# A change to a kernel

A Trainium2 kernel in raw Bass. Each change is traced through the code before it is run; then its result is given, and at the end why.

## The inputs

From the reference program:

~~~python
kernel_name = 'mk_audio_tower_d2_tok_aud1d768_r4_823f70'
~~~

The reference program's inputs, by name, type and shape:

~~~text
x: float32 [16, 40000]
L0_tok_mel_filters: float32 [40, 51]
L0_tok_dct: float32 [13, 40]
L0_tok_w_proj: float32 [13, 192]
L0_tok_b_proj: float32 [192]
L0_attn_w_qkv: float32 [192, 576]
L0_attn_w_proj: float32 [192, 192]
L0_attn_b_proj: float32 [192]
L0_ffn_Wr: float32 [192, 8]
L0_ffn_br: float32 [8]
L0_ffn_Wgu: float32 [8, 192, 384]
L0_ffn_bgu: float32 [8, 384]
L0_ffn_Wd: float32 [8, 192, 192]
L0_ffn_bd: float32 [8, 192]
L1_attn_w_qkv: float32 [576, 192]
L1_attn_b_qkv: float32 [576]
L1_attn_w_proj: float32 [192, 192]
L1_attn_b_proj: float32 [192]
L1_attn_projection: float32 [64, 16]
L1_ffn_router_w: float32 [16, 192]
L1_ffn_w1: float32 [192, 3072]
L1_ffn_w2: float32 [3072, 192]
~~~

## The kernel

This version passes the check below. Parts that the changes do not touch are left out, as marked.

~~~python
from contextlib import ExitStack
import numpy as np
import concourse.bass as bass
from concourse import mybir
F32 = mybir.dt.float32
ALU = mybir.AluOpType
ACT = mybir.ActivationFunctionType
AX = mybir.AxisListType
B = 16
P = 125
N = 2 * P
G = 2 * B
C = 192
HEADS = 12
DH = C // HEADS
VW = DH + 1
FRAME = 100
BINS = FRAME // 2 + 1
MELS = 40
MFCC = 13
TOPK = 100
E0 = 8
T0 = E0 * C // 128
E1 = 16
T1 = 24
M = 64
EPS_LN = 1e-5
EPS_LOG = 1e-6
EPS_RELU = 1e-3
ALPHA = 1.702
LIMIT = 7.0
BIG = 3.0e38
CH = 2 * N
NCH = B * N // CH
ROUNDS = (TOPK + 7) // 8
WINDOW = 16
AIM = TOPK - WINDOW // 2 - 0.5
GUESS = 0.2833 / 2.7
FULL = 1024.0
SHIFT = (WINDOW - 0.5) / 2
EDGE = (WINDOW / 2) ** 2 - ((WINDOW - 1) / 2) ** 2
SLOPE = 1.0 / (2.7 * 193.2)
FAR = 4096.0
UH = 4
UT = 2 * UH
UNITS = 3 * B
UB = 6
class Chain:
    def __init__(self, eng, sem):
        self.eng, self.sem, self.k = eng, sem, 0
    def start(self):
        self.eng.sem_clear(self.sem)
        self.k = 0
    def mark(self, ins):
        self.k += 1
        ins.then_inc(self.sem, 1)
    def settle(self):
        if self.k:
            self.wait()
    def wait(self, but=0):
        self.eng.wait_ge(self.sem, self.k - but)
    def link(self, ins):
        self.mark(ins)
        self.wait()
def ge(eng, sem, value):
    if isinstance(value, int) and value <= 0:
        return
    eng.wait_ge(sem, value)
def batches(eng, body):
    body(0, 0, True, False)
    body(1, 1, False, False)
    with eng.Fori(2, B - 2, 2) as i:
        body(i, 0, False, False)
        body(i + 1, 1, False, False)
    body(B - 2, 0, False, False)
    body(B - 1, 1, False, True)
def unit(b, g, p, k):
    n = g - k
    bb, gg, pp = b + n // 3, n % 3, (p + n // 3) % 2
    if isinstance(bb, int) and not 0 <= bb < B:
        return None
    return bb, gg, pp, 3 * bb + gg, 3 * pp + gg
def qk_slot(u):
    return u[4] % 2
n_par = qk_slot
X_AT = 40
LG_AT = 41
COMB_AT = 46
UP_AT = 47
DOWN_AT = UP_AT + 3
END_AT = UP_AT + 15
CN_AT = END_AT + 3
CX_AT = CN_AT + 1
CQ_AT = CX_AT + 1
CF_AT = CQ_AT + 2
CC_AT = CF_AT + 6
CO_AT = CC_AT + 1
CT_AT = CO_AT + 1
CP_AT = CT_AT + 1
CEND_AT = CP_AT + 1
SLOTS = 12 * (B - 1) + CEND_AT + 1
GUS, DNS = 3, 4
RING = 4
def slots():
    for T in range(SLOTS):
        yield T, T // 12, T // 4 % 3, T % 4, T // 12 % 2
def at_slot(T, offset):
    b, rest = divmod(T - offset, 12)
    return b if rest == 0 and 0 <= b < B else None
def m0_at(T, offset):
    b, t = divmod(T - offset, 12)
    return (b, t) if 0 <= b < B else None
def has(b):
    return not isinstance(b, int) or 0 <= b < B
def build(nc, d, out):
    with ExitStack() as ctx:
        def sb(name, shape):
            return ctx.enter_context(nc.sbuf_tensor(name, shape, F32))
        def sem(name):
            return ctx.enter_context(nc.semaphore(name))
        bank = [ctx.enter_context(nc.psum_tensor(f"bank{i}", [128, 512], F32)) for i in range(8)]
        pair = sb("pair", [128, 8 * N])
        w = {name: sb("w_" + name, list(ap.shape)) for name, ap in d.items()
             if name not in ("frames", "btok", "d_1", "d_2", "c_bqk", "b_g", "b_u", "b_d")}
        w["c_bqk"] = sb("w_c_bqk", [128, 8])
# ... lines 126 to 129 left out
        def phase():
            at[0] = 0
        def own(shape, area=arena):
            n = int(np.prod(shape[1:]))
            at[0] += n
            assert at[0] <= area.shape[1], (at[0], area.shape)
            v = area[0:shape[0], at[0] - n:at[0]]
            names = "abcde"[:len(shape) - 1]
            if len(names) == 1:
                return v
            sizes = {k: x for k, x in zip(names, shape[1:])}
            return v.rearrange(f"p ({' '.join(names)}) -> p {' '.join(names)}", **sizes)
# ... lines 142 to 155 left out
        hb = sb("hb", [P, 2, C])
        carrier = sb("carrier", [128, 4])
        mv = [sb(f"mv{i}", [P, G, 2]) for i in range(4)]
        std = sb("std", [P, G, 1])
# ... lines 160 to 174 left out
        T_LO, Y_LO, T_HI, Y_HI = range(4)
# ... lines 176 to 194 left out
        side = ctx.enter_context(nc.sbuf_tensor("side", [P, 2, 3 * UT], mybir.dt.int32))
        lost = ctx.enter_context(nc.sbuf_tensor("lost", [1, 1], mybir.dt.int32))
        badi = ctx.enter_context(nc.sbuf_tensor("badi", [1, 1], mybir.dt.int32))
# ... lines 198 to 203 left out
        rep = sb("rep", [P, 2, 16])
        r8 = sb("r8", [P, 2, 8])
        t8 = sb("t8", [P, 2, 8])
        dl = sb("dl", [P, 2, 16])
        el = sb("el", [P, 2, 16])
        em = sb("em", [P, 2, 16])
        den = sb("den", [P, 2, 1])
        rden = sb("rden", [P, 2, 1])
        comb = sb("comb", [P, 2, 16])
        combT = sb("combT", [16, 2, N])
        phase()
        extra = sb("extra", [128, 8 * N + 512])
        act = own([128, 2, N], extra)
        hid0 = own([128, 2, N], extra)
        xTb = own([128, 2, 2, N], extra)
        xnb = own([P, 2, 256], extra)
        rows = nc.dram_tensor("comb_rows", [2, E0, N], F32, kind="Internal").ap()
        phase()
        crows = own([1, E1 * N])
        cbcs = own([128, 2, E1, N])
        hid, gl = (pair[:, 4 * N * i:4 * N * (i + 1)].rearrange("p (a i n) -> p a i n", a=2, i=2)
                   for i in (0, 1))
        phase()
        osb = own([P, 2, 2, C], extra)
        bd2 = sb("bd2", [E0, C])
        bup1 = sb("bup1", [128, T0])
        qT = sb("qT", [128, 2, 2, N])
        bhalf = sb("bhalf", [128, 8])
        qp = sb("qp", [128, 2 * 3, N])
        kp = sb("kp", [P, 2, HEADS * M])
        xTc = sb("xTc", [128, 2, N])
        vc = sb("vc", [P, 2, HEADS, VW])
        wgu = sb("wgu", [128, GUS, 2, 2, 128])
        wdn = sb("wdn", [128, DNS, C])
        cbd = sb("cbd", [128, HEADS // 2, 2 * VW])
        loaded = {n: sem("ld_" + n) for n in ("tok", "a", "b", "c", "d")}
        consts_set, under_set = sem("consts_set"), sem("under_set")
# ... lines 241 to 259 left out
        full_step = sem("full_step")
        e_set, p_set = sem("e_set"), sem("p_set")
        pt_ps, pt_set, pv_ps = sem("pt_ps"), sem("pt_set"), sem("pv_ps")
        rsum_set = [sem("rsum_setA"), sem("rsum_setC")]
        o_set = [sem("o_setA"), sem("o_setC")]
        ot_ps = [sem("ot_psA"), sem("ot_psC")]
        ot_set = [sem("ot_setA"), sem("ot_setC")]
        proj_ps = [sem("proj_psA"), sem("proj_psC")]
        h_set = {k: sem("h_set_" + k) for k in "ABCD"}
        lg_ps = [sem("lg_ps0"), sem("lg_ps1")]
        rt_step = sem("rt_step")
        lg_read = sem("lg_read")
        dl_set = [sem("dl_set0"), sem("dl_set1")]
        el_set = [sem("el_set0"), sem("el_set1")]
        comb_set = [sem("comb_set0"), sem("comb_set1")]
        ct_ps = [sem("ct_ps0"), sem("ct_ps1")]
        ct_set = [sem("ct_set0"), sem("ct_set1")]
        row_set = [sem("row_set0"), sem("row_set1")]
        bc_set = sem("bc_set")
        wgu_set = [sem(f"wgu_set{i}") for i in range(GUS)]
        wdn_set = [sem(f"wdn_set{i}") for i in range(DNS)]
        ring_set = [sem(f"ring_set{i}") for i in range(RING)]
        up_ps = [sem("up_ps0"), sem("up_ps1")]
        gate_set, u_set, tanh_set = sem("gate_set"), sem("u_set"), sem("tanh_set")
        gc_set, act_set = sem("gc_set"), sem("act_set")
        gelu_set = sem("gelu_set")
        hid_set = [sem("hid_set0"), sem("hid_set1")]
        down_ps = [sem("down_ps0"), sem("down_ps1")]
        stored = [sem("stored_even"), sem("stored_odd")]
        cq_ps, cq_set = sem("cq_ps"), sem("cq_set")
        cv_ps, cv_set = sem("cv_ps"), sem("cv_set")
        f_ps, f_set = sem("f_ps"), sem("f_set")
        ctx_ps, ctx_set = sem("ctx_ps"), sem("ctx_set")
        co_ps = sem("co_ps")
        block = ctx.enter_context(nc.Block())
        LOADS = {
            "tok": ["dct", "wtok", "dft", "mel2"],
# ... lines 297 to 305 left out
        MO = {0: dict(ph=1, E=E0, load="b"), 1: dict(ph=3, E=E1, load="d")}
        def m1_bank(s):
            return bank[(1, 2, 3, 7)[s % 4]]
        def ring_value(b, s):
            return 64 * b + (16, 32, 64)[s // RING]
        @block.sync
        def _(sp):
            def load_up(n):
                ge(sp, up_ps[0], n + 1 - GUS)
                s = n % 12
                for i, name in enumerate(("b_g", "b_u")):
                    sp.dma_start(wgu[:, n % GUS, i, :, :],
                                 d[name][:, :, 128 * s:128 * s + 128]).then_inc(wgu_set[n % GUS], 16)
            def load_down(n):
                ge(sp, down_ps[0], n + 1 - DNS)
                sp.dma_start(wdn[:, n % DNS, :], d["b_d"][:, n % 12, :]).then_inc(wdn_set[n % DNS], 16)
            def spread_rows(b):
                dr = rows[b % 2]
                sp.wait_ge(ct_set[0], b + 1)
                ge(sp, gc_set, 12 * (b - 1))
                sp.dma_start(dr, combT[0:E0, b % 2, :]).then_inc(row_set[0], 16)
                sp.wait_ge(row_set[0], 16 * (b + 1))
                for s in range(T0):
                    n = 12 * b + s
                    ge(sp, gc_set, n + 1 - RING)
                    dst = ring[:, s % RING, :]
                    if s < E0:
                        sp.dma_start(dst, dr[s:s + 1, :].to_broadcast([128, N])).then_inc(ring_set[s % RING], 16)
                    else:
                        for lo in (0, 1):
                            e = 2 * (s - E0) + lo
                            sp.dma_start(dst[64 * lo:64 * lo + 64, :],
                                         dr[e:e + 1, :].to_broadcast([64, N])).then_inc(ring_set[s % RING], 16)
                    if n + 2 < 12 * B:
                        load_up(n + 2)
                    if n + 1 < 12 * B:
                        load_down(n + 1)
            sp.dma_start(frames, d["frames"]).then_inc(loaded["tok"], 16)
            for k in ("tok", "a", "b", "c", "d"):
                if k == "d":
                    load_up(0)
                    load_up(1)
                    load_down(0)
                    for b in range(B):
                        spread_rows(b)
                    sp.wait_ge(h_set["B"], B)
                if k == "tok":
                    sp.dma_start(mel_tok[MELS:MELS + 1, :], d["btok"]).then_inc(loaded["tok"], 16)
                for name in LOADS[k]:
                    if name == "d_1":
                        dst, of = w["d_1"], d["d_1"]
                        sp.dma_start(dst[:, 0, :], of[:, 0, :]).then_inc(loaded[k], 16)
                        for lo in (0, 1):
                            half = dst[64 * lo:64 * lo + 64, 1, :].rearrange("p (t x n) -> p t x n", x=2, n=256)
                            sp.dma_start(half[:, :, lo, :], of[0:64, 1, :].rearrange(
                                "p (t x n) -> p t x n", x=2, n=256)[:, :, lo, :]).then_inc(loaded[k], 16)
                    else:
                        sp.dma_start(w[name][:], d[name]).then_inc(loaded[k], 16)
                if k == "c":
                    bias, of = w["c_bqk"], d["c_bqk"]
                    sp.dma_start(bias[:, 0:4], of).then_inc(loaded[k], 16)
                    sp.dma_start(bias[64:128, 4:8], of[0:64, :]).then_inc(loaded[k], 16)
                    sp.dma_start(bias[0:64, 4:8], of[64:128, :]).then_inc(loaded[k], 16)
        @block.gpsimd
        def _(pool):
            pool.memset(lge, 1.0)
            pool.memset(ones_col[:], 1.0)
            pool.memset(c_log[:], EPS_LOG)
            pool.memset(c_ln[:], EPS_LN)
            pool.memset(vaug[:], 1.0)
            pool.memset(vc[:], 1.0)
            pool.memset(cbd[:], 0.0)
            pool.memset(lg[:], -BIG)
            pool.memset(carrier[0:1, 1:4], 0.0)
            pool.memset(t8[:], -BIG).then_inc(consts_set, 1)
            def spread(b, p):
                pool.wait_ge(row_set[1], (b + 1) * 16)
                ge(pool, hid_set[1], (b - 1) * 12)
                pool.tensor_tensor(carrier[0:1, 1:2], carrier[0:1, 2:3], carrier[0:1, 2:3], ALU.add)
                ins = pool.partition_broadcast(cbcs[:, p, :, :].rearrange("q e n -> q (e n)"), crows)
                ins.then_inc(bc_set, 1)
            def body(b, p, first, last):
                if first:
                    spread(0, 0)
                if not last:
                    spread(b + 1, 1 - p)
            batches(pool, body)
        @block.tensor
        def _(pe):
            ident = w["ident"]
            def two_k(dst, lhs, rhs):
                for t in (0, 1):
                    ins = pe.matmul(dst, lhs(t), rhs(t), start=t == 0, stop=t == 1)
                return ins
            def transposes(src, dst):
                for t in (0, 1):
                    for half in (0, 1):
                        ins = pe.transpose(dst[:, t * N + half * P:t * N + half * P + P],
                                           src[:, half, 128 * t:128 * t + 128], ident[0:P, 0:P])
                return ins
            def x_transpose(ph, b, p, src=None):
                pe.wait_ge(xn_set[ph], b + 1)
                transposes(xn[:, p, :, :] if src is None else src, bank[0]).then_inc(xt_ps[ph], 1)
            def token_major(dst, b, p, wt, n, src=xT):
                for half in (0, 1):
                    ins = two_k(dst[0:P, half * n:half * n + n],
                                lambda t: src[:, p, t, half * P:half * P + P],
                                lambda t: wt[:, t, :])
                return ins
# ... lines 415 to 442 left out
            def a_qk(u):
                b, g, p, n, _ = u
                pe.wait_ge(xt_set[0], b + 1)
                ge(pe, qk_set, n)
                ge(pe, bad_read, n - 5)
                for i in (0, 1):
                    ins = two_k(bank[1][:, i * N:(i + 1) * N],
                                lambda t: w["a_qk"][:, t, g, i, :],
                                lambda t: xT[:, p, t, :])
                ins.then_inc(qk_ps, 1)
            def a_v(b, p):
                pe.wait_ge(xt_set[0], min(b + 2, B))
                token_major(bank[0], b, p, w["a_v"], C).then_inc(v_ps, 1)
            def a_scores(u, s):
                n = u[3]
                if s == 0:
                    pe.wait_ge(qk_set, n + 1)
                ge(pe, s_set, UH * n + s)
                r = 32 * s
                for half in (0, 1):
                    ins = pe.matmul(bank[2][0:P, half * (N + 1):(half + 1) * (N + 1)],
                                    qk[r:r + DH, qk_slot(u), 0, half * P:half * P + P],
                                    qk[r:r + DH, qk_slot(u), 1, :], start=True, stop=True)
                ins.then_inc(s_ps, 1)
            def a_flag(n):
                pe.wait_ge(bad_set, n + 1)
                ge(pe, bad_read, n)
                pe.wait_ge(qk_set, min(n + 6, UNITS))
                pe.matmul(bank[1][0:1, 2 * N:2 * N + 1], bad[:], ones_col[0:P, :],
                          start=True, stop=True).then_inc(bad_ps, 1)
            def a_pt(u, s):
                n = u[3]
                pe.wait_ge(p_set, UH * n + s + 1)
                ge(pe, pt_set, UH * n + s)
                for kh in (0, 1):
                    for half in (0, 1):
                        ins = pe.transpose(
                            bank[3][0:P, kh * N + half * P:kh * N + half * P + P],
                            p_sb[:, s % 2, half, kh * P:kh * P + P], ident[0:P, 0:P])
                ins.then_inc(pt_ps, 1)
# ... lines 483 to 495 left out
            def o_transpose(k, b, dst):
                pe.wait_ge(o_set[k], b + 1)
                transposes(o_sb[:], dst).then_inc(ot_ps[k], 1)
            def project(k, b, dst, wp):
                pe.wait_ge(ot_set[k], b + 1)
                for half in (0, 1):
                    ins = two_k(dst[0:P, half * C:(half + 1) * C],
                                lambda t: oT[:, t, half * P:half * P + P],
                                lambda t: wp[:, t, :])
                ins.then_inc(proj_ps[k], 1)
            def a_proj(b):
                project(0, b, bank[0], w["a_p"])
            def route(m, b, p):
                E = MO[m]["E"]
                pe.wait_ge(xt_set[MO[m]["ph"]], b + 1)
                if m == 0:
                    token_major(bank[0], b, p, w["b_r"], E, xTb).then_inc(lg_ps[0], 1)
                else:
                    ge(pe, ct_set[1], b)
                    token_major(bank[4], b, p, w["d_r"], E).then_inc(lg_ps[1], 1)
            def comb_transpose(m, b, p):
                pe.wait_ge(comb_set[m], b + 1)
                E = MO[m]["E"]
                for half in (0, 1):
                    ins = pe.transpose(bank[4 * m][0:E, 64 + half * P:64 + half * P + P],
                                       comb[:, half, 0:E], ident[0:P, 0:P])
                ins.then_inc(ct_ps[m], 1)
            def m0_up(b, s):
                n = 12 * b + s
                pe.wait_ge(wgu_set[n % GUS], 32 * (n // GUS + 1))
                ge(pe, u_set, n)
                for i in (0, 1):
                    ins = two_k(bank[5][:, i * N:(i + 1) * N],
                                lambda t: wgu[:, n % GUS, i, t, :], lambda t: xTb[:, b % 2, t, :])
                ins.then_inc(up_ps[0], 1)
            def m0_down(b, s):
                D = bank[6]
                if s == 0:
                    ge(pe, h_set["B"], b)
                    pe.wait_ge(ct_set[0], b + 1)
                    for half in (0, 1):
                        pe.matmul(D[0:P, half * C:(half + 1) * C],
                                  combT[0:E0, b % 2, half * P:half * P + P], bd2[:],
                                  start=half == 0, stop=False, skip_group_check=True)
                n = 12 * b + s
                pe.wait_ge(wdn_set[n % DNS], 16 * (n // DNS + 1))
                pe.wait_ge(hid_set[0], n + 1)
                for half in (0, 1):
                    ins = pe.matmul(D[0:P, half * C:(half + 1) * C],
# ... lines 545 to 548 left out
            def c_qk(b, i):
                if i == 0:
                    pe.wait_ge(xt_set[2], b + 1)
                    ge(pe, h_set["C"], b)
                else:
                    pe.wait_ge(cq_set, 4 * b + 2)
                for tile in (0, 1):
                    at = (0, 128, C, 256)[2 * i + tile]
                    ins = two_k(bank[7][:, tile * N:(tile + 1) * N],
                                lambda t: w["c_qk"][:, t, at:at + 128], lambda t: xTc[:, t, :])
                ins.then_inc(cq_ps, 1)
            def c_v(b):
                pe.wait_ge(xt_set[2], b + 1)
                pe.wait_ge(bad_read, min(3 * b + 13, UNITS))
                for half in (0, 1):
                    ins = two_k(bank[1][0:P, half * C:half * C + C],
                                lambda t: xTc[:, t, half * P:half * P + P], lambda t: w["c_v"][:, t, :])
                ins.then_inc(cv_ps, 1)
            def c_feature(b, u):
# ... lines 568 to 571 left out
                F = bank[7]
# ... lines 573 to 587 left out
            def c_ctx(b):
                pe.wait_ge(f_set, 6 * b + 6)
                pe.wait_ge(cv_set, b + 1)
                for t in range(HEADS // 2):
                    for half in (0, 1):
                        ins = pe.matmul(bank[7][:, t * 2 * VW:(t + 1) * 2 * VW],
                                        kp[:, half, 128 * t:128 * t + 128],
                                        vc[:, half, 2 * t:2 * t + 2, :],
                                        start=half == 0, stop=half == 1)
                ins.then_inc(ctx_ps, 1)
            def c_out(b):
                pe.wait_ge(ctx_set, b + 1)
                for half in (0, 1):
                    for t in range(HEADS // 2):
                        at = (half * HEADS + 2 * t) * VW
                        ins = pe.matmul(bank[7][0:P, at:at + 2 * VW],
                                        qp[:, t, half * P:half * P + P], cbd[:, t, :],
                                        start=True, stop=True)
                ins.then_inc(co_ps, 1)
# ... lines 607 to 611 left out
            for T, i, g, s, p in slots():
                new, after, old, last = (unit(i, g, p, k) for k in (0, -1, 5, 6))
                was = (old, s - 2) if s >= 2 else (last, s + 2)
                if was[0]:
                    a_pt(*was)
# ... lines 617 to 679 left out
            def m1_up(b, p, j):
                ge(pe, gelu_set, 12 * b + 2 * j - 2)
                X, Y = (m1_bank(2 * j + x) for x in (0, 1))
                def product(U, x, i, k):
                    tile = 4 * j + 2 * x + i
                    lo = 0 if k == 0 else 64 * x
                    hi = 128 if k == 0 else lo + 64
                    return pe.matmul(U[:, i * N:(i + 1) * N], w["d_1"][lo:hi, k, 128 * tile:128 * tile + 128],
                                     xT[lo:hi, p, k, :], start=k == 0 and i == 0, stop=k == 1,
                                     skip_group_check=True)
# ... lines 690 to 696 left out
            def m1_down(b, p, s):
                D = bank[5 + p]
                if s == 0:
                    ge(pe, h_set["D"], b - 1)
                pe.wait_ge(hid_set[1], 12 * b + s + 1)
                for i in (0, 1):
                    for half in (0, 1):
                        ins = pe.matmul(D[0:P, half * C:(half + 1) * C],
                                        hid[:, s % 2, i, half * P:half * P + P], w["d_2"][:, 2 * s + i, :],
                                        start=(s == 0 and i == 0 and half == 0),
                                        stop=(s == 11 and i == 1), skip_group_check=True)
                ins.then_inc(down_ps[1], 1)
            def moe():
                pe.wait_ge(loaded["d"], n_loads["d"])
                def body(b, p, first, last):
                    if first:
                        x_transpose(3, 0, 0)
                        route(1, 0, 0)
                        comb_transpose(1, 0, 0)
                    for j in range(6):
                        m1_up(b, p, j)
                        if j == 3 and not last:
                            comb_transpose(1, b + 1, 1 - p)
                        for s in (2 * j - 2, 2 * j - 1):
                            if s >= 0:
                                m1_down(b, p, s)
                            elif not first:
                                m1_down(b - 1, 1 - p, 12 + s)
                        if not last:
                            if j == 0:
                                x_transpose(3, b + 1, 1 - p)
                            if j == 1:
                                route(1, b + 1, 1 - p)
                batches(pe, body)
                m1_down(B - 1, 1, 10)
                m1_down(B - 1, 1, 11)
            moe()
        @block.scalar
        def _(sc):
# ... lines 736 to 748 left out
            def norm_std(ph):
                sc.wait_ge(stat_set[ph], B)
                sc.activation(std[:], mv[ph][:, :, 1:2], ACT.Sqrt, bias=c_ln[0:P, :]).then_inc(std_set[ph], 1)
            def x_copy(ph, b, p, users, dst=xT):
                sc.wait_ge(xt_ps[ph], b + 1)
                for s, v in users:
                    ge(sc, s, v)
                sc.copy(dst[:, p, 0, :], bank[0][:, 0:N])
                sc.copy(dst[:, p, 1, :], bank[0][:, N:2 * N]).then_inc(xt_set[ph], 1)
            def o_copy(k, b, src):
                sc.wait_ge(ot_ps[k], b + 1)
                if k == 0:
                    ge(sc, proj_ps[1], b - 3)
                else:
                    sc.wait_ge(proj_ps[0], min(b + 4, B))
                sc.copy(oT[:, 0, :], src[:, 0:N])
                sc.copy(oT[:, 1, :], src[:, N:2 * N]).then_inc(ot_set[k], 1)
            norm_std(0)
            def a_qk(u):
                n = u[3]
                sc.wait_ge(qk_ps, n + 1)
                ge(sc, s_ps, UH * (n - 1))
                sc.copy(qk[:, qk_slot(u), 0, 0:N], bank[1][:, 0:N])
                sc.activation(qk[:, qk_slot(u), 1, 0:N], bank[1][:, N:2 * N], ACT.Copy,
                              accum_out=qk[:, qk_slot(u), 1, N:N + 1]).then_inc(qk_set, 1)
            def a_v(b, p):
                sc.wait_ge(v_ps, b + 1)
                ge(sc, pv_ps, 12 * (b - 1))
                for half in (0, 1):
                    ins = sc.copy(vaug[:, p, half, :, 0:DH],
                                  bank[0][0:P, half * C:(half + 1) * C].rearrange("p (a d) -> p a d", a=HEADS))
                ins.then_inc(v_set, 1)
            def a_s(u, s):
                n, ub = u[3:]
                if s == 0:
                    ge(sc, p_set, UH * (n - 5))
                sc.wait_ge(s_ps, UH * n + s + 1)
                sc.copy(s_sb[:, ub, 2 * s:2 * s + 2, :].rearrange("p t n -> p (t n)"),
                        bank[2][0:P, 0:2 * (N + 1)]).then_inc(s_set, 1)
# ... lines 788 to 808 left out
            def a_pt(u, s):
                n = u[3]
                sc.wait_ge(pt_ps, UH * n + s + 1)
                ge(sc, pv_ps, UH * n + s - 1)
                sc.copy(pT[:, s % 2, :, :].rearrange("p g n -> p (g n)"),
                        bank[3][0:P, 0:2 * N]).then_inc(pt_set, 1)
            def a_exp(u, s):
                n, ub = u[3:]
                ge(sc, p_set, UH * n + s - 1)
                for half in (0, 1):
                    t = 2 * s + half
                    ins = sc.activation(e_sb[:, s % 2, half, :], s_sb[:, ub, t, 0:N], ACT.Exp,
                                        bias=nmx[:, ub, t:t + 1], scale=float(DH) ** -0.5)
                ins.then_inc(e_set, 1)
            x_copy(0, 0, 0, [])
            a_qk(unit(0, 0, 0, 0))
            def ct_copy(m, b, p):
                E = MO[m]["E"]
                sc.wait_ge(ct_ps[m], b + 1)
                ge(sc, row_set[m], 16 * (b - 1))
                if m == 0:
                    ge(sc, down_ps[0], 12 * (b - 1))
                sc.copy(combT[0:E, p, :], bank[4 * m][0:E, 64:64 + N]).then_inc(ct_set[m], 1)
            def send_row(b, p):
                sc.wait_ge(ct_set[1], b + 1)
                ge(sc, bc_set, b)
                sc.dma_start(crows, combT[0:E1, p, :]).then_inc(row_set[1], 16)
            def store(b, p):
                sc.wait_ge(h_set["D"], b + 1)
                sc.dma_start(out[b], osb[:, p, :, :]).then_inc(stored[p], 16)
            def r_exp(m, b):
                E = MO[m]["E"]
                sc.wait_ge(dl_set[m], b + 1)
                sc.activation(el[:, :, 0:E], dl[:, :, 0:E], ACT.Exp).then_inc(el_set[m], 1)
            def b_std(b):
                sc.wait_ge(stat_set[1], b + 1)
                ge(sc, rstd_set[1], b)
                sc.activation(std[:, 2 * b:2 * b + 2, :], mv[1][:, 2 * b:2 * b + 2, 1:2], ACT.Sqrt,
                              bias=c_ln[0:P, :]).then_inc(std_set[1], 1)
            def c_std(b):
                sc.wait_ge(stat_set[2], b + 1)
                sc.activation(std[:, 2 * b:2 * b + 2, :], mv[2][:, 2 * b:2 * b + 2, 1:2], ACT.Sqrt,
                              bias=c_ln[0:P, :]).then_inc(std_set[2], 1)
            def c_x_copy(b):
                sc.wait_ge(xt_ps[2], b + 1)
                ge(sc, cq_ps, 2 * b)
                ge(sc, cv_ps, b)
                sc.copy(xTc[:, 0, :], bank[0][:, 0:N])
                sc.copy(xTc[:, 1, :], bank[0][:, N:2 * N]).then_inc(xt_set[2], 1)
            def c_qk(b, i):
                sc.wait_ge(cq_ps, 2 * b + i + 1)
                ge(sc, f_ps, 6 * b)
                for tile in (0, 1):
                    sc.activation(qT[:, i, tile, :], bank[7][:, tile * N:(tile + 1) * N], ACT.Identity,
                                  bias=bhalf[:, (0, 1, 2, 7)[2 * i + tile]:(1, 2, 3, 8)[2 * i + tile]],
                                  scale=float(DH) ** -0.25).then_inc(cq_set, 1)
            def c_v(b):
                sc.wait_ge(cv_ps, b + 1)
                ge(sc, ctx_ps, b)
                for half in (0, 1):
                    ins = sc.copy(vc[:, half, :, 0:DH],
                                  bank[1][0:P, half * C:(half + 1) * C].rearrange("p (a d) -> p a d", a=HEADS))
                ins.then_inc(cv_set, 1)
            def m0_tanh(b, s):
                n = 12 * b + s
                sc.wait_ge(gate_set, n + 1)
                ge(sc, act_set, n - 1)
                sc.activation(tanh[:, s % 2, :], gate[:, s % 2, :], ACT.Tanh,
                              scale=ALPHA / 2).then_inc(tanh_set, 1)
            sc.wait_ge(bhalf_set, 1)
            for T, i, g, s, p in slots():
                new, after, old, last = (unit(i, g, p, k) for k in (0, -1, 5, 6))
                if old:
                    a_exp(old, s)
# ... lines 883 to 897 left out
                if counted and s:
                    a_count(counted, k, 0)
                was = (old, s - 2) if s >= 2 else (last, s + 2)
                if was[0]:
                    a_pt(*was)
# ... lines 903 to 932 left out
            def moe():
                norm_std(3)
                def body(b, p, first, last):
                    if first:
                        x_copy(3, 0, 0, [])
                        r_exp(1, 0)
                        ct_copy(1, 0, 0)
                        send_row(0, 0)
                    for s in range(12):
                        sc.wait_ge(up_ps[1], 12 * b + s + 1)
                        ge(sc, hid_set[1], 12 * b + s - 1)
                        sc.activation(gl[:, s % 2, :, :].rearrange("p i n -> p (i n)"),
                                      m1_bank(s)[:, 0:2 * N],
                                      ACT.Gelu_apprx_tanh).then_inc(gelu_set, 1)
                        if s == 9 and not first:
                            store(b - 1, 1 - p)
                        if not last:
                            if s == 1:
                                x_copy(3, b + 1, 1 - p, [(up_ps[1], 12 * b)])
                            if s == 3:
                                r_exp(1, b + 1)
                            if s == 6:
                                ct_copy(1, b + 1, 1 - p)
                                send_row(b + 1, 1 - p)
                batches(sc, body)
            moe()
            store(B - 1, 1)
# ... lines 960 to 962 left out
        def _(dv):
# ... lines 964 to 972 left out
            def carry():
                dv.memset(carrier[0:1, 0:1], 0.0)
            def token_statistics(b):
                for half in (0, 1):
                    stats.mark(dv.bn_stats(st6[:, half, :], hb[:, half, :]))
                stats.wait()
                for half in (0, 1):
                    stats.mark(dv.bn_aggr(mvb[:, half, :], st6[:, half, :]))
                stats.wait()
                dv.tensor_copy(mv[0][:, bass.ds(2 * b, 2), :], mvb[:]).then_inc(stat_set[0], 1)
            def norm_rstd(ph):
                dv.wait_ge(std_set[ph], 1)
                dv.reciprocal(rstd[ph][:], std[:]).then_inc(rstd_set[ph], 1)
                dv.wait_ge(rstd_set[ph], 1)
            def normalise(ph, b, p):
                ge(dv, xt_ps[ph], b - 1)
                for half in (0, 1):
                    g = 2 * b + half
                    ins = dv.tensor_scalar(xn[:, p, half, 0:C], h[:, g, :], mv[ph][:, g, 0:1],
                                           rstd[ph][:, g, :], ALU.subtract, ALU.mult)
                    if ph == 3:
                        ins = dv.tensor_scalar(xn[:, p, half, C:256], h[:, g, 128:C], mv[ph][:, g, 0:1],
                                               rstd[ph][:, g, :], ALU.subtract, ALU.mult)
                ins.then_inc(xn_set[ph], 1)
            def add_experts(b):
                dv.wait_ge(down_ps[0], 12 * b + 12)
                hv = h[:, 2 * b:2 * b + 2, :].rearrange("p g c -> p (g c)")
                dv.tensor_tensor(hv, hv, bank[6][0:P, 0:2 * C], ALU.add).then_inc(h_set["B"], 1)
            def add_to_h(ph, b, acc, ready, value, hs):
                dv.wait_ge(ready, value)
                hv = h[:, 2 * b:2 * b + 2, :].rearrange("p g c -> p (g c)")
                dv.tensor_tensor(hv, hv, acc[0:P, 0:2 * C], ALU.add).then_inc(hs, 1)
                statistics(ph, b)
            def statistics(ph, b):
                stats.start()
                dv.wait_ge(h_set[" ABC"[ph]], b + 1)
                ge(dv, stat_set[ph], b)
                for half in (0, 1):
                    stats.mark(dv.bn_stats(sums[ph - 1][:, half, :], h[:, 2 * b + half, :]))
                stats.wait()
                for half in (0, 1):
                    ins = dv.bn_aggr(mv[ph][:, 2 * b + half, :], sums[ph - 1][:, half, :])
                ins.then_inc(stat_set[ph], 1)
# ... lines 1016 to 1026 left out
            dv.tensor_scalar(bhalf[:], w["c_bqk"][:], float(DH) ** -0.25, None, ALU.mult).then_inc(bhalf_set, 1)
            dv.tensor_scalar(bup1[:], w["b_bu"][:], 1.0, None, ALU.add).then_inc(bup1_set, 1)
            dv.tensor_scalar(bd2[:], w["b_bd"][:], 2.0, None, ALU.mult).then_inc(bd2_set, 1)
            norm_rstd(0)
# ... lines 1031 to 1033 left out
            def a_steps(b, g, p):
# ... lines 1035 to 1048 left out
                def flat(x):
                    return x.rearrange("p k t -> p (k t)")
# ... lines 1051 to 1054 left out
                top.mark(dv.tensor_scalar(side[:, 1, :], count, middle, None, ALU.is_ge))
                top.link(dv.tensor_scalar(miss, count, -1.0, middle, ALU.mult, ALU.add))
                for i, (tt, yy) in enumerate(((T_LO, Y_LO), (T_HI, Y_HI))):
                    top.mark(dv.copy_predicated(end[tt], side[:, i, :], t))
# ... lines 1059 to 1068 left out
                top.link(dv.tensor_tensor(width, width, inverse, ALU.mult))
                dv.tensor_tensor(flat(thr[:, q, 1:4, :]), t, width, ALU.add).then_inc(step_set, 1)
            def a_start_and_rank(u, r):
                top.settle()
                top.start()
                if u:
                    n, ub = u[3:]
                    way, mx = tiny[:, 0, :], rowmax[:, ub, :]
                    q = 1 - n_par(u)
                    first, end = thr[:, q, 0, :], ends[:, q, :, 0, :]
                    dv.wait_ge(s_set, UH * (n + 1))
                    top.mark(dv.tensor_reduce(mx, s_sb[:, ub, :, 0:N], AX.X, ALU.max))
# ... lines 1081 to 1115 left out
                if r:
                    top.wait(but=1 if u else 0)
                    ge(dv, bad_ps, nr)
                    dv.scalar_tensor_tensor(bad[:], outside, FULL, ties[:],
                                            ALU.mult, ALU.add).then_inc(bad_set, 1)
                if u:
                    top.wait()
                    dv.scalar_tensor_tensor(end[:, T_HI, :], way, FAR * SLOPE, first,
                                            ALU.mult, ALU.add).then_inc(start_set, 1)
            def a_flag(u):
                n = u[3]
                dv.wait_ge(bad_ps, n + 1)
                dv.tensor_copy(badi[:], bank[1][0:1, 2 * N:2 * N + 1]).then_inc(bad_read, 1)
            def a_load_flag(u):
                dv.wait_ge(bad_read, u[3] + 1)
                dv.reg_load(flag, badi[0:1, 0:1])
            def a_full(u):
                n, ub = u[3:]
                m = n_par(u)
                with dv.If_ne(flag, 0):
# ... lines 1136 to 1145 left out
                    with dv.If_ne(flag, 0):
                        with dv.Fori(0, UT) as t:
# ... lines 1148 to 1154 left out
                            full.link(dv.tensor_scalar(mk[:, m, bass.ds(t, 1), :].rearrange("p o n -> p (o n)"),
                                                       s_sb[:, ub, bass.ds(t, 1), 0:N].rearrange("p o n -> p (o n)"),
                                                       m8[:, at:at + 1], -0.5, ALU.is_le, ALU.add))
                        full.start()
                        full.link(dv.memset(rank[:, m, :], 0.0))
            def a_hot(u):
                m = n_par(u)
                top.settle()
                top.start()
                top.link(dv.tensor_tensor(hot[:], w["iota"][:].rearrange("p (o i) -> p o i", o=1).to_broadcast([P, UT, 16]),
                                          rank[:, m, :].rearrange("p (t o) -> p t o", o=1).to_broadcast([P, UT, 16]),
                                          ALU.is_equal))
            def a_top(u, s):
# ... lines 1168 to 1183 left out
            def a_picked(u, s):
                top.wait()
                top.mark(dv.tensor_tensor(picked, hot[:, 2 * s - 2:2 * s + 2, :], m16, ALU.mult))
            def a_thresholds(u, s):
                top.wait()
                top.mark(dv.tensor_reduce(kth[:, 2 * s - 2:2 * s + 2], picked, AX.X, ALU.add))
            def a_keep(u, s):
                n, ub = u[3:]
                top.wait()
                dv.wait_ge(e_set, UH * n + s + 1)
                ge(dv, pt_ps, UH * n + s - 1)
                for half in (0, 1):
                    t = 2 * s + half
                    ins = dv.scalar_tensor_tensor(p_sb[:, s % 2, half, :], s_sb[:, ub, t, 0:N],
                                                  kth[:, t:t + 1], e_sb[:, s % 2, half, :],
                                                  ALU.is_ge, ALU.mult)
                ins.then_inc(p_set, 1)
            def divide(k, b, src, ready, value):
                dv.wait_ge(ready, value)
                if k == 0:
                    ge(dv, ot_ps[1], b - 3)
                else:
                    dv.wait_ge(ot_ps[0], min(b + 4, B))
                v = src[0:P, 0:2 * HEADS * VW].rearrange("p (g a w) -> p g a w", g=2, a=HEADS)
                dv.reciprocal(rsum[:], v[:, :, :, DH:VW]).then_inc(rsum_set[k], 1)
                dv.wait_ge(rsum_set[k], b + 1)
                dv.tensor_tensor(o_sb[:, :, 0:C].rearrange("p g (a d) -> p g a d", a=HEADS), v[:, :, :, 0:DH],
                                 rsum[:].to_broadcast([P, 2, HEADS, DH]),
                                 ALU.mult).then_inc(o_set[k], 1)
            normalise(0, 0, 0)
# ... lines 1214 to 1217 left out
            def router(m, b, steps):
                E = MO[m]["E"]
# ... lines 1220 to 1233 left out
                best = t8 if m == 0 else r8
                dv.tensor_tensor(dl[:, :, 0:E], lg[:, :, 0:E], r8[:, :, 0:1].to_broadcast([P, 2, E]),
                                 ALU.subtract).then_inc(dl_set[m], 1)
                for half in (0, 1):
                    steps.mark(dv.match_replace(rep[:, half, 0:16], best[:, half, :], lg[:, half, 0:16], BIG))
                steps.wait()
            def router_weights(m, b, steps):
                E = MO[m]["E"]
# ... lines 1242 to 1244 left out
                steps.link(dv.scalar_tensor_tensor(em[:, :, 0:E], rep[:, :, 0:E], BIG / 2, el[:, :, 0:E],
                                                   ALU.is_gt, ALU.mult))
                steps.link(dv.tensor_reduce(den[:], em[:, :, 0:E], AX.X, ALU.add))
                steps.link(dv.reciprocal(rden[:], den[:]))
                ge(dv, ct_ps[m], b)
                if m == 0:
                    steps.link(dv.tensor_scalar(rden[:], rden[:], 0.5, None, ALU.mult))
                dv.tensor_tensor(comb[:, :, 0:E], em[:, :, 0:E],
                                 rden[:].to_broadcast([P, 2, E]), ALU.mult).then_inc(comb_set[m], 1)
            def b_normalise(b):
                dv.wait_ge(std_set[1], b + 1)
                ge(dv, xt_ps[1], b)
                ge(dv, xt_ps[2], b - 2)
                dv.reciprocal(rstd[1][:, 2 * b:2 * b + 2, :], std[:, 2 * b:2 * b + 2, :]).then_inc(rstd_set[1], 1)
                dv.wait_ge(rstd_set[1], b + 1)
                for half in (0, 1):
                    g = 2 * b + half
                    ins = dv.tensor_scalar(xnb[:, half, 0:C], h[:, g, :], mv[1][:, g, 0:1],
                                           rstd[1][:, g, :], ALU.subtract, ALU.mult)
                ins.then_inc(xn_set[1], 1)
            def c_normalise(b):
                dv.wait_ge(std_set[2], b + 1)
                dv.wait_ge(xt_ps[1], min(b + 3, B))
                dv.reciprocal(rstd[2][:, 2 * b:2 * b + 2, :], std[:, 2 * b:2 * b + 2, :]).then_inc(rstd_set[2], 1)
                dv.wait_ge(rstd_set[2], b + 1)
                for half in (0, 1):
                    g = 2 * b + half
                    ins = dv.tensor_scalar(xnb[:, half, 0:C], h[:, g, :], mv[2][:, g, 0:1],
                                           rstd[2][:, g, :], ALU.subtract, ALU.mult)
                ins.then_inc(xn_set[2], 1)
            def c_feature(b, u):
                dv.wait_ge(f_ps, 6 * b + u + 1)
                F = bank[7]
# ... lines 1278 to 1283 left out
                else:
                    if u == 3:
                        ge(dv, ctx_ps, b)
                    dst, src = kp[:, (u - 3) // 2, 0:512], F[0:P, 0:512]
                dv.tensor_scalar(dst, src, 0.0, EPS_RELU, ALU.max, ALU.add).then_inc(f_set, 1)
            def c_context(b):
                dv.wait_ge(ctx_ps, b + 1)
                ge(dv, co_ps, b)
                v = bank[7][:, 0:HEADS * VW].rearrange("q (t i w) -> q t i w", t=HEADS // 2, i=2)
                for i in (0, 1):
                    ins = dv.tensor_copy(cbd[64 * i:64 * i + 64, :, i * VW:(i + 1) * VW],
                                         v[64 * i:64 * i + 64, :, i, :])
                ins.then_inc(ctx_set, 1)
            def m0_first(b, s):
                n = 12 * b + s
                U = bank[5]
                dv.wait_ge(up_ps[0], n + 1)
                ge(dv, gc_set, n - 1)
                ge(dv, tanh_set, n - 1)
                dv.tensor_scalar(gate[:, s % 2, :], U[:, 0:N], w["b_bg"][:, s:s + 1], LIMIT,
                                 ALU.add, ALU.min).then_inc(gate_set, 1)
                ge(dv, hid_set[0], n - 1)
                dv.tensor_scalar(up[:, s % 2, :], U[:, N:2 * N], bup1[:, s:s + 1], LIMIT + 1.0,
                                 ALU.add, ALU.min).then_inc(u_set, 1)
            def m0_weigh(b, s):
                n = 12 * b + s
                dv.wait_ge(gate_set, n + 1)
                dv.wait_ge(ring_set[s % RING], ring_value(b, s))
                ge(dv, act_set, n - 1)
                dv.tensor_tensor(gc[:, s % 2, :], gate[:, s % 2, :], ring[:, s % RING, :],
                                 ALU.mult).then_inc(gc_set, 1)
            def m0_act(b, s):
                n = 12 * b + s
                dv.wait_ge(tanh_set, n + 1)
                dv.wait_ge(gc_set, n + 1)
                ge(dv, hid_set[0], n - 1)
                dv.scalar_tensor_tensor(act[:, s % 2, :], tanh[:, s % 2, :], 1.0, gc[:, s % 2, :],
                                        ALU.add, ALU.mult).then_inc(act_set, 1)
            def m0_hidden(b, s):
                n = 12 * b + s
                dv.wait_ge(act_set, n + 1)
                dv.wait_ge(u_set, n + 1)
                ge(dv, down_ps[0], n - 1)
                dv.scalar_tensor_tensor(hid0[:, s % 2, :], up[:, s % 2, :], 1.0 - LIMIT,
                                        act[:, s % 2, :], ALU.max, ALU.mult).then_inc(hid_set[0], 1)
            routing = Chain(dv, rt_step)
            for T, i, g, s, p in slots():
                old, last = unit(i, g, p, 5), unit(i, g, p, 6)
                was, new = m0_at(T, UP_AT + 2), m0_at(T, UP_AT + 1)
                if s == 0 and old:
# ... lines 1334 to 1356 left out
                if s == 0:
                    if last:
                        a_keep(last, 3)
                    a_steps(i, g, p)
                    if old:
# ... lines 1362 to 1383 left out
                if s == 3 and unit(i, g, p, 4):
                    a_flag(unit(i, g, p, 4))
                if g == 0 and s == 2 and has(i - 3):
                    add_to_h(1, i - 3, bank[0], proj_ps[0], i - 2, h_set["A"])
                b = at_slot(T, X_AT - 1)
                if b is not None:
                    b_normalise(b)
                if g == 1 and s == 1 and has(i + 1):
                    normalise(0, i + 1, 1 - p)
                b = at_slot(T, CN_AT)
                if b is not None:
                    c_normalise(b)
                b = at_slot(T, LG_AT + 2)
                if b is not None:
                    router_weights(0, b, routing)
            def m1_hidden(b, p, s):
                dv.wait_ge(gelu_set, 12 * b + s + 1)
                ge(dv, down_ps[1], 12 * b + s - 1)
                if s == 0:
                    dv.wait_ge(bc_set, b + 1)
                if s < 4:
                    c = cbcs[:, p, 2 * s:2 * s + 2, :]
                else:
                    c = cbcs[:, p, 4 + s:5 + s, :].to_broadcast([128, 2, N])
                dv.tensor_tensor(hid[:, s % 2, :, :], gl[:, s % 2, :, :], c, ALU.mult).then_inc(hid_set[1], 1)
            def finish(b, p):
                dv.wait_ge(down_ps[1], 12 * b + 12)
                ge(dv, stored[p], 8 * (b - p))
                dv.tensor_tensor(osb[:, p, :, :].rearrange("p g c -> p (g c)"),
                                 h[:, bass.ds(2 * b, 2), :].rearrange("p g c -> p (g c)"),
                                 bank[5 + p][0:P, 0:2 * C], ALU.add).then_inc(h_set["D"], 1)
            def moe():
                norm_rstd(3)
                steps = Chain(dv, rt_step)
                def body(b, p, first, last):
                    if first:
                        normalise(3, 0, 0)
                        router(1, 0, steps)
                        router_weights(1, 0, steps)
                    if not last:
                        normalise(3, b + 1, 1 - p)
                    for s in range(12):
                        m1_hidden(b, p, s)
                        if s == 7 and not first:
                            finish(b - 1, 1 - p)
                        if not last:
                            if s == 3:
                                router(1, b + 1, steps)
                            if s == 4:
                                router_weights(1, b + 1, steps)
                batches(dv, body)
                finish(B - 1, 1)
            moe()
def _pack(a, bias=None):
    z = np.zeros((256, a.shape[1]), a.dtype)
    z[:a.shape[0]] = a
    if bias is not None:
        z[a.shape[0]] = bias
    return z.reshape(2, 128, -1).transpose(1, 0, 2)
def _dft():
    n = np.arange(FRAME)
    window = 0.54 - 0.46 * np.cos(2.0 * np.pi * n / (FRAME - 1))
    angle = 2.0 * np.pi * np.outer(n, np.arange(BINS)) / FRAME
    return [(f(angle) * window[:, None]).astype(np.float32) for f in (np.cos, np.sin)]
def _moe_order():
    e = np.arange(E0)[:, None] * C
    return np.concatenate([(e + np.arange(128)).ravel(), (e + np.arange(128, C)).ravel()])
def kernel(x, L0_tok_mel_filters, L0_tok_dct, L0_tok_w_proj, L0_tok_b_proj, L0_attn_w_qkv,
# ... lines 1452 to 1465 left out
    a["iota"] = np.tile(np.arange(16, dtype=np.float32), (P, 1))
# ... lines 1467 to 1500 left out
    for name, v in a.items():
        arrays["in_" + name] = np.ascontiguousarray(v)
        aps[name] = nc.dram_tensor("in_" + name, v.shape, F32, kind="ExternalInput").ap()
    y = nc.dram_tensor("out_h", (B, P, 2, C), F32, kind="ExternalOutput").ap()
# ... lines 1505 to 1508 left out
~~~

## The check

Each version is built for the chip and then run in the instruction-level simulator with its race detector on. The run must end, and the outputs must be finite and agree with the reference within bounds. A version can fail by a data race, a semaphore race, a deadlock, NaN or inf, wrong values, a read of memory that it has not written, or a refusal by the build. The simulator fills memory that was never written with NaN and refuses most reads of bytes that still belong to an earlier tile.

## Change 1, to the kernel above

~~~diff
--- before.py
+++ after.py
@@ -219,7 +219,7 @@
         xnb = own([P, 2, 256], extra)
         rows = nc.dram_tensor("comb_rows", [2, E0, N], F32, kind="Internal").ap()
         phase()
-        crows = own([1, E1 * N])
+        d_rows = nc.dram_tensor("d_comb_rows", [2, E1, N], F32, kind="Internal").ap()
         cbcs = own([128, 2, E1, N])
         hid, gl = (pair[:, 4 * N * i:4 * N * (i + 1)].rearrange("p (a i n) -> p a i n", a=2, i=2)
                    for i in (0, 1))
@@ -275,7 +275,7 @@
         ct_ps = [sem("ct_ps0"), sem("ct_ps1")]
         ct_set = [sem("ct_set0"), sem("ct_set1")]
         row_set = [sem("row_set0"), sem("row_set1")]
-        bc_set = sem("bc_set")
+        bc_set = [sem(f"bc_set{i}") for i in range(4)]
         wgu_set = [sem(f"wgu_set{i}") for i in range(GUS)]
         wdn_set = [sem(f"wdn_set{i}") for i in range(DNS)]
         ring_set = [sem(f"ring_set{i}") for i in range(RING)]
@@ -340,6 +340,13 @@
                         load_up(n + 2)
                     if n + 1 < 12 * B:
                         load_down(n + 1)
+            def spread_d(b, p):
+                sp.wait_ge(row_set[1], 16 * (b + 1))
+                ge(sp, hid_set[1], 12 * (b - 1))
+                for q in range(4):
+                    sp.dma_start(cbcs[:, p, 4 * q:4 * q + 4, :].rearrange("q e n -> q (e n)"),
+                                 d_rows[p:p + 1, 4 * q:4 * q + 4, :].rearrange("o e n -> o (e n)").to_broadcast(
+                                     [128, 4 * N])).then_inc(bc_set[q], 16)
             sp.dma_start(frames, d["frames"]).then_inc(loaded["tok"], 16)
             for k in ("tok", "a", "b", "c", "d"):
                 if k == "d":
@@ -361,6 +368,9 @@
                                 "p (t x n) -> p t x n", x=2, n=256)[:, :, lo, :]).then_inc(loaded[k], 16)
                     else:
                         sp.dma_start(w[name][:], d[name]).then_inc(loaded[k], 16)
+                if k == "d":
+                    for b in range(B):
+                        spread_d(b, b % 2)
                 if k == "c":
                     bias, of = w["c_bqk"], d["c_bqk"]
                     sp.dma_start(bias[:, 0:4], of).then_inc(loaded[k], 16)
@@ -376,20 +386,7 @@
             pool.memset(vc[:], 1.0)
             pool.memset(cbd[:], 0.0)
             pool.memset(lg[:], -BIG)
-            pool.memset(carrier[0:1, 1:4], 0.0)
             pool.memset(t8[:], -BIG).then_inc(consts_set, 1)
-            def spread(b, p):
-                pool.wait_ge(row_set[1], (b + 1) * 16)
-                ge(pool, hid_set[1], (b - 1) * 12)
-                pool.tensor_tensor(carrier[0:1, 1:2], carrier[0:1, 2:3], carrier[0:1, 2:3], ALU.add)
-                ins = pool.partition_broadcast(cbcs[:, p, :, :].rearrange("q e n -> q (e n)"), crows)
-                ins.then_inc(bc_set, 1)
-            def body(b, p, first, last):
-                if first:
-                    spread(0, 0)
-                if not last:
-                    spread(b + 1, 1 - p)
-            batches(pool, body)
         @block.tensor
         def _(pe):
             ident = w["ident"]
@@ -831,8 +828,7 @@
                 sc.copy(combT[0:E, p, :], bank[4 * m][0:E, 64:64 + N]).then_inc(ct_set[m], 1)
             def send_row(b, p):
                 sc.wait_ge(ct_set[1], b + 1)
-                ge(sc, bc_set, b)
-                sc.dma_start(crows, combT[0:E1, p, :]).then_inc(row_set[1], 16)
+                sc.dma_start(d_rows[p], combT[0:E1, p, :]).then_inc(row_set[1], 16)
             def store(b, p):
                 sc.wait_ge(h_set["D"], b + 1)
                 sc.dma_start(out[b], osb[:, p, :, :]).then_inc(stored[p], 16)
@@ -1399,8 +1395,8 @@
             def m1_hidden(b, p, s):
                 dv.wait_ge(gelu_set, 12 * b + s + 1)
                 ge(dv, down_ps[1], 12 * b + s - 1)
-                if s == 0:
-                    dv.wait_ge(bc_set, b + 1)
+                if s in (0, 2, 4, 8):
+                    dv.wait_ge(bc_set[(0, 2, 4, 8).index(s)], 16 * (b + 1))
                 if s < 4:
                     c = cbcs[:, p, 2 * s:2 * s + 2, :]
                 else:
~~~

### Trace

1. The diff, hunk by hunk.
 - Layout: `crows` (arena offset 0, 4000 floats) is removed. DRAM `d_rows` [2, 16, 250] is added, and `cbcs` moves from arena columns 4000..11999 to 0..7999.
 - Semaphores: `bc_set` becomes four semaphores.
 - SP: `spread_d` is defined, with one wait on `row_set[1]`, one on `hid_set[1]`, and four broadcast DMAs into `cbcs[:, p, 4q:4q+4, :]`, each adding 16 to `bc_set[q]`.
 - SP: after the "d" loads it is called for b = 0..15.
 - Pool: the `carrier[0:1, 1:4]` memset, `spread` and its batches are removed.
 - ScalarE: `send_row` loses `ge(sc, bc_set, b)` and writes `d_rows[p]`.
 - VectorE: `m1_hidden` waits at s = 0, 2, 4, 8 on `bc_set[0..3]` for 16(b+1).

2. Shapes and space. `combT[0:E1, p, :]` is 16 by 250, and so is `d_rows[p]`. Each quarter reads [1, 1000] broadcast to [128, 1000] and writes `cbcs` rows of 1000 contiguous floats in one parity. This is the form that `spread_rows` uses for its own broadcasts, with partitions in dim 0. The arena need drops from 12000 to 8000 floats. The zero-stride DRAM source is allowed here; it is a destination that may not name an element twice. Nothing here is refused.

3. Does moving `cbcs` to arena column 0 meet bytes still in use? Partitions 1..127 of columns 0..3999 are newly overwritten; their earlier owners are in the left-out lines. The first write waits for `row_set[1]` at 16. That needs `send_row(0, 0)`, which needs `ct_set[1]`, PE's `comb_transpose(1, 0, 0)`, `comb_set[1]`, and VectorE's `router` and `normalise(3, 0, 0)`. Those follow `norm_rstd(3)`, whose `std_set[3]` needs `stat_set[3]` at B. So the first write stands behind all earlier phases on those engines, through the same chain the Pool broadcast had. SP's own ring DMAs were consumed by VectorE's `m0_weigh`, long before. Columns 0..3999 were already reserved for this phase by `crows`.

4. The quarters against their readers. For s = 0..3 the read is experts 2s, 2s+1: s = 0, 1 touch 0..3 (q 0), and s = 2, 3 touch 4..7 (q 1). For s ≥ 4 the read is expert 4+s: s = 4..7 touch 8..11 (q 2), and s = 8..11 touch 12..15 (q 3). The waits at 0, 2, 4, 8 therefore precede the first read of each quarter.

5. Overwriting `cbcs`. `spread_d(b)` waits `ge(sp, hid_set[1], 12 * (b - 1))`. At b = 2 that is 12, the end of `m1_hidden(0, 11)`, the last reader of parity 0. At b = 15 it is 168, the end of body 13. The buffer is free in each case.

6. Does losing `ge(sc, bc_set, b)` expose `d_rows` or `row_set[1]`? `send_row(b + 1, 1 - p)` is issued at s = 6 of body b, after `ge(sc, hid_set[1], 12 * b + s - 1)`, that is 12b+5. That count means `m1_hidden(b, 0..4)` finished. For b = 1 it writes `d_rows[0]` for batch 2, last read by `spread_d(0)`. All four quarters of batch 0 were waited for in `m1_hidden(0, 0)` to `m1_hidden(0, 8)`, and those come before count 17. The DRAM write is ordered.

7. `row_set[1]`: at the issue of `send_row(1)`, count 5 implies VectorE passed `bc_set[0]` ≥ 16, which implies SP passed `row_set[1]` ≥ 16. So two row DMAs are never in flight on that semaphore. `ct_copy(1, b)` waits for 16(b-1), which covers reuse of `combT` two batches back. Both close through the quarter 0 chain.

8. Can two DMAs be in flight on one `bc_set[q]`? The issue of `spread_d(1)` needs `row_set[1]` ≥ 32, from `send_row(1)`, and `hid_set[1]` ≥ 0, which is no wait. `send_row(1)` carries the knowledge of hid count 5: the waits at s = 0, 2, 4 have passed, so `bc_set[0]`, `bc_set[1]` and `bc_set[2]` each stand at 16 with their DMAs landed. These three close.

9. The same question for q = 3. VectorE waits `bc_set[3]` ≥ 16 only in `m1_hidden(0, 8)`, which produces hid count 9. Other routes into `send_row(1)`:
 - `up_ps[1]` at 7 comes from PE's `m1_up(0, 0, 3)`, with `gelu_set` at 4.
 - `ct_set[1]` at 2 comes from `comb_transpose(1, 1)`, issued by PE at j = 3, which needs `comb_set[1]` at 2.
 - That comes from `router_weights(1, 1)`, placed after `m1_hidden(0, 4)`.
 None reaches s = 8. SP itself never waits on `bc_set[3]`.

10. Consequence for q = 3. SP may issue the batch 1 quarter 3 DMA while the batch 0 quarter 3 DMA is unfinished, and both add to `bc_set[3]`. The waiting `bc_set[3]` ≥ 16 can be filled from both. The Trainium skill's DMA page states this hazard: engines finish independently, completion is not FIFO per issuing engine, and two DMAs in flight sharing a semaphore can satisfy a wait before the first has landed. Sharing SP's queue gives no order between the two increments. In a middle batch, b = 7, the wait for 128 has the same gap: `spread_d(8)` needs hid 84 and `send_row(8)` count 89, while the quarter 3 wait comes before count 93. At b = 15 no later broadcast exists, so the last trip is clean.

11. Does the gap also leave the data unordered? Batches 0 and 1 write different parities of `cbcs`. The read at s = 8 of batch 0 could be early only because of the shared count, so the semaphore is the root. The batch 2 write of parity 0 waits for hid 12, after s = 8 of batch 0.

12. Removed Pool work. `carrier[0:1, 0:1]` is still written by `carry`. The printed readers of columns 1..3 were only in `spread`, and `consts_set` is still raised. No printed wait on the old scalar `bc_set` remains.

13. Liveness. SP's order is the "d" loads, then `spread_d(0)`. PE's wait for `loaded["d"]` depends only on DMAs issued before it. `spread_d(1)` needs progress to hid 5, which needs only batch 0's broadcasts. No cycle appears.

14. Weighing. Layout, shapes, DRAM reuse and liveness close. One fault stands: nothing orders `spread_d(b + 1)`'s increment of `bc_set[3]` with VectorE's wait for 16(b+1) at s = 8. It is structural from b = 0, whatever the actual timing, and the race detector is expected to report it before any value is wrong. The left-out parts of `router` and `router_weights` run before s = 8 in VectorE's order and are unlikely to supply the missing wait. The forecast is a semaphore race on `bc_set[3]`.

Verdict before the run: it fails with a semaphore race (chance of passing: 10 in 100).

### Result

The version failed with a semaphore race.

~~~text
SemaphoreRace: DVE (I-33020) waits for semaphore $198 bc_set3 >= 16, which can be met by SP (I-1543) (incremented it to 16) and also by SP (I-1548) (incremented it to 32): on hardware the wait may pass after either.
~~~

## Trying a fix

Step 9 found this fault. In the message, `I-1543` is batch 0's quarter 3 broadcast and `I-1548` batch 1's; DVE's wait for 16 is `m1_hidden(0, 0, 8)`. SP must learn of `hid_set[1]` 12b-3 before issuing quarter 3; quarters 0 to 2 already close through count 12b-7.

~~~diff
--- before.py
+++ after.py
@@ -345,4 +345,6 @@
                 ge(sp, hid_set[1], 12 * (b - 1))
                 for q in range(4):
+                    if q == 3:
+                        ge(sp, hid_set[1], 12 * b - 3)
                     sp.dma_start(cbcs[:, p, 4 * q:4 * q + 4, :].rearrange("q e n -> q (e n)"),
                                  d_rows[p:p + 1, 4 * q:4 * q + 4, :].rearrange("o e n -> o (e n)").to_broadcast(
~~~

Count 12b-3 is reached by `m1_hidden` of batch b-1 at s = 8, after its wait on `bc_set[3]`, so the next 16 comes after that wait. At b = 0 the value is negative and `ge` emits nothing. The count needs only quarters of earlier batches, so no cycle forms. The remaining risk is another fault hidden behind the first, such as an earlier owner of arena columns 0..3999 in left-out lines; the chain of step 3 makes that unlikely. Chance of passing: 90 in 100.

The patched version passed the check.

The pass confirms that gating quarter 3 ends the reported race. It cures the fault, but the patched version was not run on a chip. Batch b's quarter 3 can no longer be issued before batch b-1's s = 8 product. "SP must learn" is too strong: SP waiting on `bc_set[3]` for 16b would also order the increments. The forecast's view of columns 0..3999 guesses at left-out owners. No other printed place needs mending.

## Why change 1 failed

The deciding rule is in the Trainium skill's DMA page: two DMAs in flight on one semaphore can fill a count before the first has landed. Before the change, `ge(sc, bc_set, b)` held each row until the earlier batch's whole broadcast had finished, so no later increment could be under way. A chip could read stale quarter 3 data (not run).

The trace in hindsight. The forecast was right. Steps 8 to 10 decided it, by separating quarter 3 from the three quarters that count 5 covers.

Step 6 does not show, for the failing version, what it says: "The DRAM write is ordered". Count 17 includes the wait `bc_set[3]` >= 16, but step 10 shows that mixed increments can meet it. That wait therefore does not prove batch 0's quarter 3 read of `d_rows[0]` complete; the next quarter 3 wait, for 32, comes only before count 21.

Step 5 has the same gap in its ground where it says "The buffer is free in each case": hid count 12 shows that batch 0's reads are done, but not by itself that its quarter 3 DMA has landed. The last sentence of step 11 does not close this. In the patched version the wait for 16 is passed before batch 1's quarter 3 DMA is issued, so batch 0's DMA alone can meet it, and likewise in later batches.

Step 3 rested on left-out lines for earlier arena owners, and step 14 guessed at the unseen routers. The result confirms the quarter 3 race at the first batch. The failing run tests only some of the other closures; the patched version's simulator run is consistent with the rest.

To carry over. When one completion semaphore is split by piece and an old back-pressure wait is removed, check for each piece that the next DMA on the same semaphore can issue only after its consumer's wait is passed, or only after all the increments which that wait counts have come. Look especially at the piece waited for last. A gap there also undermines any buffer reuse argued from that wait.
